# A change to a kernel

A Trainium2 kernel in raw Bass. Each change is traced through the code before it is run; then its result is given, and at the end why.

## The inputs

From the reference program:

~~~python
kernel_name = 'mk_decoder_preln_d1_seqx_r8_5b6403'
~~~

The reference program's inputs, by name, type and shape:

~~~text
x: float32 [32, 128, 128]
ctx_1024: float32 [32, 77, 128]
L0_attn_Wq: float32 [128, 128]
L0_attn_bq: float32 [128]
L0_attn_Wk: float32 [128, 128]
L0_attn_bk: float32 [128]
L0_attn_Wv: float32 [128, 128]
L0_attn_bv: float32 [128]
L0_attn_Wp: float32 [128, 128]
L0_attn_bp: float32 [128]
L0_xattn_Wq: float32 [128, 128]
L0_xattn_bq: float32 [128]
L0_xattn_Wk: float32 [128, 128]
L0_xattn_bk: float32 [128]
L0_xattn_Wv: float32 [128, 128]
L0_xattn_bv: float32 [128]
L0_xattn_Wo: float32 [128, 128]
L0_xattn_bo: float32 [128]
L0_ffn_Wg: float32 [128, 8]
L0_ffn_bg: float32 [8]
L0_ffn_W1: float32 [8, 128, 512]
L0_ffn_b1: float32 [8, 512]
L0_ffn_W2: float32 [8, 512, 128]
L0_ffn_b2: float32 [8, 128]
L0_ffn_gamma: float32 [128]
L0_ffn_beta: float32 [128]
~~~

## The kernel

This version passes the check below. Parts that the changes do not touch are left out, as marked.

~~~python
import concourse.bass as bass
from concourse import mybir
from contextlib import ExitStack
F32 = mybir.dt.float32
F16 = mybir.dt.float16
BF16 = mybir.dt.bfloat16
I32 = mybir.dt.int32
U32 = mybir.dt.uint32
ALU = mybir.AluOpType
ACT = mybir.ActivationFunctionType
AX = mybir.AxisListType
P = 128
SEQS, L, D, LC = 32, 128, 128, 77
H, HD = 16, 8
GS = 4
NG = SEQS // GS
TOK = GS * L
CTOK = GS * LC
NJ, NB = 4, 4
VW = 32
VG = 16
SCALE = 1.0 / 8.0 ** 0.5
EPS = 1e-5
E, HID = 8, 512
NTOK = SEQS * L
TOPK = 2
HC = HID // P
REGION = NTOK + P
ROUND = 8
NT = -(-((NTOK * TOPK) // P + E - 1) // ROUND) * ROUND
# ... lines 31 to 39 stand in the diff
class Step:
    def __init__(self, at, slot, cross):
        self.at, self.slot, self.cross = at, slot, cross
        self.seq = slot - LAG if cross else slot
        self.group, self.i = self.seq // GS, self.seq % GS
        self.keys = LC if cross else L
def steps_of():
    out = []
    for slot in range(SLOTS):
# ... lines 49 to 53 left out
STEPS = steps_of()
NS = len(STEPS)
SELF_STEP = {st.seq: st.at for st in STEPS if not st.cross}
CROSS_STEP = {st.seq: st.at for st in STEPS if st.cross}
def plan():
    items, jobs = {}, {}
    def put(step, turn, name, g):
        items.setdefault((step, turn), []).append((name, g))
    def job(step, what, g):
        jobs.setdefault((step, what), []).append(g)
    for g in range(NG):
# ... lines 65 to 107 stand in the diff
    return ITEMS.get((st.at, j), [])
def jobs_at(step, what):
    return JOBS.get((step, what), [])
FIRST_ITEMS = [(name, g) for g in range(2) for name in ("xnt", "q", "rq", "k", "rk", "v")]
STEP_ITEMS = [it for st in STEPS for j in range(NJ) for it in items_at(st, j)]
TAIL_ITEMS = [(name, NG - 1) for name in ("x3t", "log", "pos")]
ITEM_NO = {it: n for n, it in enumerate(FIRST_ITEMS + STEP_ITEMS + TAIL_ITEMS)}
def item(name, g):
    n = ITEM_NO[(name, g)]
    return n % 2, n // 2 + 1
def decoder_layer(nc, x, ctx_t, w_self, b_self, bp, w_cross, b_cross, bo, wg, bg, w1, b1, w2, b2,
# ... lines 119 to 121 left out
    with stack:
        def sb(name, shape, dt=F32):
            return stack.enter_context(nc.sbuf_tensor(name, shape, dt))
        def pb(name, shape, dt=F32):
            return stack.enter_context(nc.psum_tensor(name, shape, dt))
        def sem(name):
            return stack.enter_context(nc.semaphore(name))
        x_rows = x.rearrange("(g i) l d -> l g i d", i=GS)
        out_rows = out.rearrange("s l d -> l s d")
        routed = nc.dram_tensor("routed", (SPARE + P, PAYW), F32, kind="Internal").ap()
        expert_out = nc.dram_tensor("expert_out", (YROWS + P, D), F32, kind="Internal").ap()
        def parts_in_dram(name, width):
            return nc.dram_tensor(name, (2, P, width), F16, kind="Internal").ap()
        q_parts, k_parts = parts_in_dram("q_parts", TOK), parts_in_dram("k_parts", TOK)
        q2_parts, k2_parts = parts_in_dram("q2_parts", TOK), parts_in_dram("k2_parts", CTOK)
# ... lines 137 to 146 left out
        onesr = sb("onesr", [P, NB, P], BF16)
        idf = sb("idf", [P, P])
# ... lines 149 to 156 stand in the diff
        ebaser, iota8 = etab[:, 0, :], etab[:, 1, :]
# ... lines 158 to 171 stand in the diff
        rpart = sb("rpart", [P, 2, 2, TOK], F16)
        qs = sb("qs", [P, 2, NB, TOK], F16)
        ks = sb("ks", [P, 2, NB, TOK], F16)
        va = sb("va", [P, 2, GS * H * VW + VG])
# ... lines 176 to 184 stand in the diff
        rs2 = sb("rs2", [P, 1])
        xn2 = sb("xn2", [P, 2 * GS, D])
        x2t = sb("x2t", [P, TOK])
        q2part = sb("q2part", [P, 2, TOK], F16)
        q2s = sb("q2s", [P, 2, NB, TOK], F16)
# ... lines 190 to 193 left out
        rden = sb("rden", [P, H])
# ... lines 195 to 202 stand in the diff
        lg = sb("lg", [P, GS, E])
        top = sb("top", [P, GS, 8])
        topi = sb("topi", [P, GS, 8], U32)
        topf = sb("topf", [P, GS, TOPK])
        hot = sb("hot", [P, GS, TOPK, E])
        hotb = sb("hotb", [P, GS, E], BF16)
        gap = sb("gap", [P, GS])
        gexp = sb("gexp", [P, GS])
        gden = sb("gden", [P, GS])
        minus1 = sb("minus1", [P, GS])
        seen = sb("seen", [P, E])
        seenb = sb("seenb", [P, E], BF16)
        gsum = sb("gsum", [P, 2, E])
        slot = sb("slot", [P, GS, E])
        picked = sb("picked", [P, GS, TOPK, E])
        destf = sb("destf", [P, GS, TOPK])
        dest = sb("dest", [P, GS, TOPK], I32)
# ... lines 220 to 253 left out
        S = [pb(f"S{i}", [P, 512]) for i in range(2)]
        ST = [pb(f"ST{i}", [P, 512]) for i in range(2)]
        AV = pb("AV", [P, 512])
        SM = pb("SM", [P, 512])
        W = [pb(f"W{i}", [P, 512]) for i in range(2)]
        SUM = (S[0], S[1], ST[0], ST[1])
        SUMS = AV[:, 0:2 * L]
        PROJ, MAXT, TURNED, ROWS = SM[:, 0:D], SM[:, 0:64].bitcast(BF16), SM[:, 0:2 * L], SM[:, 0:L]
        s_ready = sem("s_ready")
        s_first = sem("s_first")
# ... lines 264 to 275 stand in the diff
        s_nmt = sem("s_nmt")
# ... lines 277 to 280 left out
        s_proj = sem("s_proj")
        s_res = sem("s_res")
# ... lines 283 to 290 left out
        s_raw1 = sem("s_raw1")
# ... lines 292 to 303 left out
        s_xn1 = sem("s_xn1")
        s_parts = sem("s_parts")
        s_x1 = sem("s_x1")
        s_xn2 = sem("s_xn2")
        s_gap = sem("s_gap")
        s_gexp = sem("s_gexp")
        s_keep = [sem(f"s_keep{i}") for i in range(2)]
# ... lines 311 to 321 stand in the diff
        s_out = sem("s_out")
        s_park = {name: sem(f"s_park_{name}") for name in ("q", "k", "q2", "k2")}
        s_rep = {name: sem(f"s_rep_{name}") for name in ("q", "k", "q2", "k2")}
        WARM = 16
# ... lines 326 to 329 left out
        def scat_count(g):
            return 16 * (GS * TOPK * (g + 1) + 1)
# ... lines 332 to 378 left out
        CONSTS = (
            (idb[:, :], ident_bf), (wraw2, w_cross[:, 0:2, :]), (wcross[:, :, :], w_cross[:, 2:4, :]),
            (bcross[:, :], b_cross), (bprow, bp.partition_broadcast(P)), (borow, bo.partition_broadcast(P)),
        ) + tuple((bqk2[32 * b:32 * b + 32, :], by_row(b_cross, 3, b)) for b in range(NB)) + tuple(
            (onesr[32 * j:32 * j + 32, :, :], ones_rows[32 * j:32 * j + 32, j, :, :]) for j in range(NJ))
        LATER = (
            (upperb[:, :], upper), (etab[:, :, :], ebase), (wgs[:, :], wg), (rowid[:, :, :], row_id),
            (bgrow[:, :], bg.partition_broadcast(P)), (b1s[:, :], b1),
# ... lines 387 to 393 stand in the diff
            sp.dma_start(xin[:, 0, :, :], x_rows[:, 0, :, :]).then_inc(s_x[0], 16)
            for dst, src in FIRST:
                sp.dma_start(dst, src).then_inc(s_first, 16)
# ... lines 397 to 410 stand in the diff
                sp.dma_start(ctxb[:, :], ctx_t[:, g * CTOK:(g + 1) * CTOK]).then_inc(s_ctx, 16)
# ... lines 412 to 414 left out
            def spread(name, dram, rows, g, first, last):
                sp.wait_ge(s_park[name], 16 * (g + 1))
                if g >= 2:
                    for k in range(2):
                        sp.wait_ge(s_st[k], NJ // 2 * (last[(g - 2) * GS + GS - 1] + 1))
                for c in range(4):
                    h = c // 2 if first else c % 2
                    sp.dma_start(rows[c::4, :, :], dram[h].rearrange("(b i) n -> i b n", b=NB)).then_inc(s_rep[name], 16)
            def park_q(g):
                sp.wait_ge(s_parts, 2 * g + 1)
                park("q", q_parts, rpart[:, 0, :, :], g)
            def park_k(g):
                sp.wait_ge(s_parts, 2 * g + 2)
                park("k", k_parts, rpart[:, 1, :, :], g)
            def spread_q(g):
# ... lines 430 to 442 stand in the diff
                at = slice(g * GS * D, (g + 1) * GS * D)
                sp.dma_start(xn3all[:, at].rearrange("p (i d) -> p i d", d=D), pay[:, g % 2, :, 0, 0:D]).then_inc(s_keep[g % 2], 16)
            for g in range(2):
                park_q(g)
                park_k(g)
                spread_q(g)
                spread_k(g)
# ... lines 450 to 476 stand in the diff
                    weights(n - 20)
            sp.wait_ge(s_scat, 16)
            sp.dma_start(routed[SPARE:SPARE + P, :], filler[:, :]).then_inc(s_fill, 16)
            sp.wait_ge(s_cnti, 1)
            for e in range(E):
                c = sp.value_load(countsi[0:1, e:e + 1], min_val=0, max_val=NTOK)
                sp.dma_start(routed[bass.ds(c + e * REGION, P), :], filler[:, :]).then_inc(s_fill, 16)
            sp.wait_ge(s_fill, 16 * (E + 1))
            sp.wait_ge(s_scat, scat_count(NG - 1))
            sp.wait_ge(s_tab, 1)
            def load(m, c):
                row = sp.value_load(tab[0:1, 1, bass.ds(m * ROUND + c, 1)], min_val=0, max_val=SPARE)
                sp.dma_start(xr[:, c, :], routed[bass.ds(row, P), :]).then_inc(s_xr[c], 16)
# ... lines 490 to 510 left out
        def _(pe):
            mm = nc.tensor.matmul
# ... lines 513 to 515 left out
            def heads_of(st, j, b):
                rows = slice(32 * j, 32 * j + 32)
# ... lines 518 to 524 left out
            def score(st, p, b):
                q, k = heads_of(st, row_tile(p), b)
                ins = mm(S[p % 2][:, b * st.keys:(b + 1) * st.keys], q, k, start=True, stop=True)
# ... lines 528 to 536 left out
            def shifted(st, m, beside):
# ... lines 538 to 544 left out
                def part(j, b):
                    rows = slice(32 * j, 32 * j + 32)
                    return rows, ST[j % 2][0:st.keys, b * L:(b + 1) * L]
                pair = (2 * m, 2 * m + 1)
                for b in range(NB):
                    for j in pair:
                        rows, o = part(j, b)
# ... lines 552 to 554 left out
                    for j in pair:
                        rows, o = part(j, b)
                        q, k = heads_of(st, j, b)
                        ins = mm(o, k, q, start=False, stop=True)
# ... lines 559 to 562 left out
            def values(st, m):
# ... lines 564 to 577 left out
            def maxima_turned(st):
                pe.wait_ge(s_max, NJ * st.at + NJ)
                if st.at >= 3:
                    pe.wait_ge(s_res, st.at - 2)
                tr(MAXT, nmp[:, st.at % 2, :, :].rearrange("p j c -> p (j c)"), idb[:, :]).then_inc(s_maxt, 1)
            def sums_turned(st):
# ... lines 584 to 586 left out
                else:
                    pe.wait_ge(s_res, st.at)
# ... lines 589 to 593 left out
                tr(ROWS, onorm[:, :, :].rearrange("p h c -> p (h c)"), idf[:, :]).then_inc(s_rows, 1)
# ... lines 595 to 601 stand in the diff
                if c > 1:
                    pe.wait_ge(s_wf[bank], c - 1)
                if name == "xnt":
                    pe.wait_ge(s_xn1, g * GS + GS)
                    for i in range(GS):
                        last = tr(w[:, i * L:(i + 1) * L], xn1[:, i, :], idf[:, :])
# ... lines 608 to 655 left out
            def dense(n, bank):
                some = onesr[:, :, :].rearrange("p b c -> p (b c)")
                for _ in range(n):
                    mm(bank, idb[:, :], some[:, 0:bank.shape[1]], start=True, stop=True)
# ... lines 660 to 685 left out
            pe.wait_ge(s_bvb, 2)
# ... lines 687 to 694 stand in the diff
                if st.at == 0:
# ... lines 696 to 699 left out
            values(STEPS[-1], 1)
# ... lines 701 to 758 left out
        def _(act):
# ... lines 760 to 776 left out
            def rows_out(st):
                act.wait_ge(s_rows, st.at + 1)
                if st.at:
                    act.wait_ge(s_proj, st.at)
                move(onormt[:, :], ROWS, s_onormt)
            def high_part(g, k):
                act.wait_ge(s_sum, 2 * g + k + 1)
                if g:
                    act.wait_ge(s_park["q" if k == 0 else "k"], 16 * g)
                act.activation(rpart[:, k, 0, :], ra[:, k, :], ACT.Copy).then_inc(s_rhi, 1)
            def work(name, g):
                bank, c = item(name, g)
# ... lines 789 to 791 left out
                act.wait_ge(s_w[bank], c)
                if name == "xnt":
                    move(xnt[:, :], w[:, :], s_wf[bank])
                elif name == "v":
                    move(va[:, g % 2, VG:].rearrange("p (n c) -> p n c", c=VW)[:, :, 0:HD],
                         w[:, :].rearrange("p (n c) -> p n c", c=HD), s_wf[bank])
                elif name == "k2":
                    if g:
                        act.wait_ge(s_park["k2"], 16 * g)
# ... lines 801 to 807 stand in the diff
                    move(x2t[:, :], w[:, :], s_wf[bank])
                elif name == "q2":
                    if g:
                        act.wait_ge(s_park["q2"], 16 * g)
                    act.activation(q2part[:, 0, :], w[:, :], ACT.Identity, bias=bqk2[:, 0:1]).then_inc(s_q2hi, 1)
                elif name == "x3t":
                    move(xn3t[:, :], w[:, :], s_wf[bank])
                    act.activation(pay[:, g % 2, :, 1, 0:D], pay[:, g % 2, :, 0, 0:D], ACT.Copy).then_inc(s_copy, 1)
            def gate(g):
                act.wait_ge(s_gap, g + 1)
                act.activation(gexp[:, :], gap[:, :], ACT.Exp).then_inc(s_gexp, 1)
            def step(st):
# ... lines 820 to 826 left out
                if after:
# ... lines 828 to 843 stand in the diff
            act.wait_ge(s_first, 16 * len(FIRST))
# ... lines 845 to 847 left out
            for name, g in FIRST_ITEMS:
                if name == "v":
                    act.wait_ge(s_set, SET_STEPS)
# ... lines 851 to 888 left out
        def _(dve):
            V = nc.vector
            dve.wait_ge(s_ready, 1)
            def bias_rows():
                dve.wait_ge(s_const, 16 * len(CONSTS))
# ... lines 894 to 912 stand in the diff
                if p == 0 and st.at >= 2:
                    dve.wait_ge(s_maxt, st.at - 1)
                V.tensor_reduce(nmp[:, st.at % 2, row_tile(p), 0:NB], S[p % 2][:, 0:NB * st.keys].rearrange("p (b k) -> p b k", b=NB),
                                AX.X, ALU.max, negate=True).then_inc(s_max, 1)
            def norm_rows(st):
# ... lines 918 to 920 left out
                o = TURNED.rearrange("p (h c) -> p h c", c=VG)
                V.reciprocal(rden[:, :], o[:, :, HD:HD + 1].rearrange("p h c -> p (h c)")).then_inc(s_rden, 1)
                dve.wait_ge(s_rden, st.at + 1)
# ... lines 924 to 940 stand in the diff
                dve.wait_ge(s_res, n + 1)
                V.bn_stats(st2[:, n % 2, :], row_of(st)).then_inc(s_raw2, 1)
# ... lines 943 to 945 left out
                V.bn_aggr(mv2[:, n % 2, :], st2[:, n % 2, :]).then_inc(s_x1, 1)
            def work(name, g):
                bank, c = item(name, g)
                w = W[bank]
                w3 = w[:, :].rearrange("p (i l) -> p i l", i=GS)
                if name in ("q", "rq", "k", "rk"):
                    n = ("q", "rq", "k", "rk").index(name)
                    table, to = (sinb, rb) if n % 2 else (cosb, ra)
                    dve.wait_ge(s_w[bank], c)
                    if n % 2 == 0 and g:
                        dve.wait_ge(s_parts, 2 * (g - 1) + n // 2 + 1)
                    V.scalar_tensor_tensor(
                        to[:, n // 2, :].rearrange("p (i l) -> p i l", i=GS), w3, bqk[:, n:n + 1],
                        table[:, :].unsqueeze(1).to_broadcast([P, GS, L]), ALU.add, ALU.mult).then_inc(s_wf[bank], 1)
# ... lines 960 to 976 left out
            def routed_step(g, n, ins, alone=False, wait=True):
                ins.then_inc(s_route, 1)
                if wait and alone:
                    dve.wait_ge(s_route, g * CHOOSE + n)
                elif wait:
                    dve.wait_ge(s_route, g * CHOOSE + n)
            def choose(g, w, bank, c):
                dve.wait_ge(s_w[bank], c)
                V.tensor_tensor(lg[:, :, :], w[:, 0:GS * E].rearrange("p (i e) -> p i e", e=E),
                                bgrow[:, :].unsqueeze(1).to_broadcast([P, GS, E]), ALU.add).then_inc(s_wf[bank], 1)
                dve.wait_ge(s_wf[bank], c)
# ... lines 988 to 991 left out
            def mark(g):
                n = 2 * GS
                dve.wait_ge(s_route, g * CHOOSE + n)
                routed_step(g, n + 1, V.tensor_copy(topf[:, :, :], topi[:, :, 0:TOPK]))
                routed_step(g, n + 2, V.tensor_tensor(
                    hot[:, :, :, :], iota8.unsqueeze(1).unsqueeze(1).to_broadcast([P, GS, TOPK, E]),
# ... lines 998 to 1026 stand in the diff
                    maxima(after, 0)
                    maxima(after, 1)
                if last:
                    residual(last)
                for g in jobs_at(st.at, "mark"):
# ... lines 1032 to 1054 left out
            for name, g in FIRST_ITEMS:
                if (name, g) == ("xnt", 1):
                    statistics(1)
                    normed_group(1)
# ... lines 1059 to 1064 stand in the diff
            for st in STEPS:
                step(st)
# ... lines 1067 to 1070 left out
            residual_statistics(STEPS[-1])
            for name, g in TAIL_ITEMS:
# ... lines 1073 to 1079 stand in the diff
                ins.then_inc(s_tabs, 1)
                nt += 1
                dve.wait_ge(s_tabs, nt)
# ... lines 1083 to 1147 left out
            def chunk_out(n):
# ... lines 1149 to 1156 left out
                V.tensor_tensor(x2all[:, at], xn3all[:, at], x2all[:, at], ALU.add).then_inc(s_fin, 1)
# ... lines 1158 to 1163 left out
        def _(pool):
# ... lines 1165 to 1167 left out
            def set_up():
                G.memset(va[:, :, :], 0.0).then_inc(s_set, 1)
# ... lines 1170 to 1199 stand in the diff
                    pool.wait_ge(s_wf[bank], c)
                G.tensor_tensor(ra[:, k, :], ra[:, k, :], rb[:, k, :], ALU.add).then_inc(s_sum, 1)
            def low_part(g, k):
                pool.wait_ge(s_rhi, 2 * g + k + 1)
                G.tensor_tensor(rpart[:, k, 1, :], ra[:, k, :], rpart[:, k, 0, :], ALU.subtract).then_inc(s_parts, 1)
            def norm_instance(st):
                n = st.at
                mean, var = mv2[:, n % 2, 0:1], mv2[:, n % 2, 1:2]
                pool.wait_ge(s_x1, n + 1)
                G.tensor_scalar(ve2[:, :], var, EPS, None, ALU.add).then_inc(s_nrm2, 1)
                pool.wait_ge(s_nrm2, 2 * n + 1)
# ... lines 1211 to 1219 stand in the diff
                        if g == 0:
                            pool.wait_ge(s_none, 4)
                        if g >= 2:
                            pool.wait_ge(s_scat, scat_count(g - 2))
# ... lines 1224 to 1290 stand in the diff
                turned(0, k)
                low_part(0, k)
            norm_group(1)
# ... lines 1294 to 1312 stand in the diff
            pool.wait_ge(s_fill, 16 * (E + 1))
            for n in range(CHUNKS):
                r = x2all[:, n * FC * D:(n + 1) * FC * D].rearrange("p (s d) -> p s d", d=D)
                G.tensor_tensor(r, r, betar[:, :].unsqueeze(1).to_broadcast([P, FC, D]), ALU.add).then_inc(s_xb, 1)
            def turn(m, c, has):
                if has(0):
# ... lines 1319 to 1322 left out
                    pool.indirect_dma_start(
                        out=expert_out,
                        out_offset=bass.IndirectOffsetOnAxis(ap=xr[:, c % ROUND, D + 1:D + 2].bitcast(U32), axis=0),
                        in_=yw[:, c % 4, :], in_offset=None, bounds_check=YROWS - 1, oob_is_err=False).then_inc(s_sc[c % 4], 16)
            expert_turns(pool, turn)
            def inverse_deviations(n):
                at = slice(n * FC, (n + 1) * FC)
                pool.wait_ge(s_nmean, n + 1)
                G.tensor_scalar(rsf[:, 1, at], mvf[:, at, 1], EPS, None, ALU.add).then_inc(s_rsf, 1)
                pool.wait_ge(s_rsf, 2 * n + 1)
                G.tensor_tensor(rsf[:, 0, at], rsf[:, 1, at], halff[:, at], ALU.pow).then_inc(s_rsf, 1)
# ... lines 1334 to 1344 left out
def layout(inputs):
# ... lines 1346 to 1379 left out
    rows = np.zeros((P, NJ, NB, P), bf16)
# ... lines 1381 to 1405 left out
~~~

## The check

Each version is built for the chip and then run in the instruction-level simulator with its race detector on. The run must end, and the outputs must be finite and agree with the reference within bounds. A version can fail by a data race, a semaphore race, a deadlock, NaN or inf, wrong values, a read of memory that it has not written, or a refusal by the build. The simulator fills memory that was never written with NaN and refuses most reads of bytes that still belong to an earlier tile.

## Change 1, to the kernel above

~~~diff
--- before.py
+++ after.py
@@ -31,9 +31,10 @@
 PAYW = D + 2
 SPARE = E * REGION
 YROWS = TOPK * NTOK
-LAG = 10
+LAG = 12
 AHEAD = 2
-RING = 12
+RING = 14
+XB = 4
 SLOTS = SEQS + LAG
 NORM = 3
 LATE = 55
@@ -65,43 +66,52 @@
         own = SELF_STEP[g * GS + GS - 1]
         if g >= 2:
             free = SELF_STEP[(g - 2) * GS + GS - 1]
-            job(free - 3, "statistics", g)
-            job(free - 2, "normed", g)
-            put(free - 1, 2, "xnt", g)
-            for j, name in enumerate(("q", "rq", "k", "rk")):
-                put(free, j, name, g)
-            job(free, "turned", g)
-            job(free + 1, "halved", g)
-            put(free + 1, 3, "v", g)
-            job(free + 3, "add_bias", g)
-        turned = own + NORM
+            made = free if g >= 4 else free - 3
+            xnt = made - 1 if g >= 4 else made
+            if g >= 3:
+                job(xnt - 3, "statistics", g)
+                job(xnt - 2, "normed", g)
+            put(xnt, 1 if g >= 4 else 0, "xnt", g)
+            for k, names in enumerate((("q", "rq"), ("k", "rk"))):
+                put(made + k, 1, names[0], g)
+                put(made + k, 3, names[1], g)
+                job(made + k, "sum", (g, k))
+                job(made + k + 1, "high", (g, k))
+                job(made + k + 2, "low", (g, k))
+                job(made + k + 2, ("park_q", "park_k")[k], g)
+            job(max(free, made + 3), "spread", g)
+            put(free + 3 if g >= 4 else free + 2, 3, "v", g)
+        if g + 4 < NG:
+            job(own + 2, "load_x", g + 4)
+        need = CROSS_STEP[g * GS] - AHEAD
         free = CROSS_STEP[(g - 2) * GS + GS - 1] + 1 if g >= 2 else 0
-        asked = max(turned + 1, free)
-        keys = asked if g >= 2 else turned - 2
-        put(turned, 2, "x2t", g)
-        put(asked, 0, "q2", g)
-        put(keys, 2, "k2", g)
-        put(keys + 1, 2, "v2", g)
-        job(asked, "rows_q2", g)
-        job(keys, "rows_k2", g)
-        job(keys + 1, "load_ctx", g + 1)
+        asked, keys = min(own + 6, need - 3), min(own + 10, need - 3) if g else 3
+        values = min(own + 11, need - 1) if g else 5
+        put(own + 4, 1, "x2t", g)
+        put(asked, 1, "q2", g)
+        put(keys, 2 if keys == asked else 1, "k2", g)
+        put(values, 1, "v2", g)
+        job(asked, "park_q2", g)
+        job(keys, "park_k2", g)
+        job(max(asked, free), "spread_q2", g)
+        job(max(keys, free), "spread_k2", g)
+        job(values, "load_ctx", g + 1)
         last = CROSS_STEP[g * GS + GS - 1]
-        chosen = last + NORM
+        job(last + NORM, "keep", g)
         if last >= LATE:
-            put(chosen, 0, "x3t", g)
-            put(chosen, 2, "log", g)
-            chosen += 1
+            put(last + 3, 0, "x3t", g)
+            put(last + 3, 2, "log", g)
+            chosen = last + 4
         else:
-            put(chosen, 3, "x3t", g)
-            put(chosen + 1, 1, "log", g)
-            chosen += 2
-        job(last + NORM, "keep", g)
+            put(last + 4, 1, "x3t", g)
+            put(last + 5, 3, "log", g)
+            chosen = last + 6
         if chosen < NS:
             job(chosen, "mark", g)
-            put(chosen, 1, "pos", g)
-            job(chosen, "place", g)
-            job(chosen + 1, "scatter", g)
-            job(chosen + 2, "scatter", g)
+            put(chosen, 3, "pos", g)
+            job(chosen, "count", g)
+            for i in range(GS):
+                job(chosen + 1 + i if last >= LATE else last + 8 + i, "scatter", (g, i))
     return items, jobs
 ITEMS, JOBS = plan()
 def items_at(st, j):
@@ -149,8 +159,8 @@
         idb = sb("idb", [P, P], BF16)
         upperb = sb("upperb", [P, P], BF16)
         onesb = sb("onesb", [P, P], BF16)
-        cself = sb("cself", [P, D])
-        ccross = sb("ccross", [P, D])
+        c3 = sb("c3", [P, 2, D], BF16)
+        three_ones = sb("three_ones", [P, P], BF16)
         wgs = sb("wgs", [P, E])
         bgrow = sb("bgrow", [P, E])
         etab = sb("etab", [P, 2, E])
@@ -158,14 +168,13 @@
         rowid = sb("rowid", [P, SEQS, TOPK], I32)
         half = sb("half", [P, GS])
         free_mark = sb("free_mark", [P, 1])
-        xin = sb("xin", [P, 2, GS, D])
+        xin = sb("xin", [P, XB, GS, D])
         ctxb = sb("ctxb", [P, CTOK])
         st1 = sb("st1", [P, GS, 6])
         mv1 = sb("mv1", [P, GS, 2])
         rs1 = sb("rs1", [P, GS])
         ve1 = sb("ve1", [P, GS])
         xn1 = sb("xn1", [P, GS, D])
-        xc = sb("xc", [P, 2, GS, D])
         xnt = sb("xnt", [P, TOK])
         ra = sb("ra", [P, 2, TOK])
         rb = sb("rb", [P, 2, TOK])
@@ -176,9 +185,7 @@
         k2part = sb("k2part", [P, 2, CTOK], F16)
         k2s = sb("k2s", [P, 2, NB, CTOK], F16)
         va2 = sb("va2", [P, 2, GS * H * VW + VG])
-        X1S = 2
-        x1 = sb("x1", [P, X1S, D])
-        x1c = sb("x1c", [P, RING, D])
+        x1 = sb("x1", [P, RING, D])
         st2 = sb("st2", [P, 2, 6])
         mv2 = sb("mv2", [P, 2, 2])
         ve2 = sb("ve2", [P, 1])
@@ -195,8 +202,9 @@
         onorm = sb("onorm", [P, H, HD])
         onormt = sb("onormt", [P, L])
         x2all = sb("x2all", [P, SEQS * D])
-        raw = x2all[:, 0:10 * D].rearrange("p (k d) -> p k d", d=D)
+        raw = x2all[:, 0:12 * D].rearrange("p (k d) -> p k d", d=D)
         wraw, wraw2, bprow, borow, bvb = raw[:, 0:4, :], raw[:, 4:6, :], raw[:, 6, :], raw[:, 7, :], raw[:, 8:10, :]
+        cfull = raw[:, 10:12, :]
         xn3all = sb("xn3all", [P, SEQS * D])
         xn3t = sb("xn3t", [P, TOK])
         pay = sb("pay", [P, 2, GS, TOPK, PAYW])
@@ -264,12 +272,11 @@
         s_const = sem("s_const")
         s_later = sem("s_later")
         s_set2 = sem("s_set2")
-        s_x = [sem(f"s_xin{i}") for i in range(2)]
+        s_x = [sem(f"s_xin{i}") for i in range(XB)]
         s_ctx = sem("s_ctx")
         s_set = sem("s_set")
         s_perm = sem("s_perm")
         s_cb = sem("s_cb")
-        s_xfree = sem("s_xfree")
         s_S = [sem(f"s_S{i}") for i in range(2)]
         s_max = sem("s_max")
         s_maxt = sem("s_maxt")
@@ -311,11 +318,10 @@
         s_edges = sem("s_edges")
         s_pay = sem("s_pay")
         s_rowid = sem("s_rowid")
+        s_counted = sem("s_counted")
         s_place = sem("s_place")
-        s_last = sem("s_last")
         s_seen = sem("s_seen")
         s_copy = sem("s_copy")
-        s_x1c = sem("s_x1c")
         s_none = sem("s_none")
         s_hot = sem("s_hot")
         s_scat = sem("s_scat")
@@ -387,7 +393,8 @@
             (b2row[:, :], b2.rearrange("e d -> (e d)").partition_broadcast(P)),
             (gammar[:, :], gamma.partition_broadcast(P)), (betar[:, :], beta.partition_broadcast(P)),
         )
-        SET_STEPS = 5
+        SET_STEPS = 9
+        C3 = 9
         block = stack.enter_context(nc.Block())
         @block.sync
         def _(sp):
@@ -397,14 +404,16 @@
             sp.dma_start(xin[:, 1, :, :], x_rows[:, 1, :, :]).then_inc(s_x[1], 16)
             for dst, src in CONSTS:
                 sp.dma_start(dst, src).then_inc(s_const, 16)
+            for g in (2, 3):
+                sp.dma_start(xin[:, g, :, :], x_rows[:, g, :, :]).then_inc(s_x[g], 16)
             def weights(e):
                 at = slice(e * HID, (e + 1) * HID)
                 sp.dma_start(w1s[:, at], w1[e, :, :]).then_inc(s_wts, 16)
                 sp.dma_start(w2s[:, at].rearrange("p (c d) -> p c d", d=D),
                              w2[e, :, :].rearrange("(c p) d -> p c d", p=P)).then_inc(s_wts, 16)
             def load_x(g):
-                sp.wait_ge(s_xfree, g - 1)
-                sp.dma_start(xin[:, g % 2, :, :], x_rows[:, g, :, :]).then_inc(s_x[g % 2], 16)
+                sp.wait_ge(s_res, SELF_STEP[(g - XB) * GS + GS - 1] + 1)
+                sp.dma_start(xin[:, g % XB, :, :], x_rows[:, g, :, :]).then_inc(s_x[g % XB], 16)
             def load_ctx(g):
                 bank, c = item("v2", g - 1)
                 sp.wait_ge(s_w[bank], c)
@@ -430,13 +439,15 @@
                 spread("q", q_parts, qs[:, g % 2, :, :], g, True, SELF_STEP)
             def spread_k(g):
                 spread("k", k_parts, ks[:, g % 2, :, :], g, False, SELF_STEP)
-            def rows_q2(g):
+            def park_q2(g):
                 sp.wait_ge(s_q2lo, g + 1)
                 park("q2", q2_parts, q2part[:, :, :], g)
-                spread("q2", q2_parts, q2s[:, g % 2, :, :], g, True, CROSS_STEP)
-            def rows_k2(g):
+            def park_k2(g):
                 sp.wait_ge(s_k2lo, g + 1)
                 park("k2", k2_parts, k2part[:, :, :], g)
+            def spread_q2(g):
+                spread("q2", q2_parts, q2s[:, g % 2, :, :], g, True, CROSS_STEP)
+            def spread_k2(g):
                 spread("k2", k2_parts, k2s[:, g % 2, :, :], g, False, CROSS_STEP)
             def keep(g):
                 sp.wait_ge(s_xn2, CROSS_STEP[g * GS + GS - 1] + 1)
@@ -450,27 +461,29 @@
                 if g == 0:
                     sp.dma_start(ctxb[:, :], ctx_t[:, 0:CTOK]).then_inc(s_ctx, 16)
                     sp.dma_start(edges[:, :], tile_edge).then_inc(s_edges, 16)
-            for g in range(2, 4):
-                load_x(g)
             for dst, src in LATER:
                 sp.dma_start(dst, src).then_inc(s_later, 16)
             for n in range(NS + NORM):
-                for g in jobs_at(n, "turned"):
+                for g in jobs_at(n, "park_q"):
                     park_q(g)
-                for g in jobs_at(n, "halved"):
+                for g in jobs_at(n, "park_k"):
                     park_k(g)
+                for g in jobs_at(n, "park_q2"):
+                    park_q2(g)
+                for g in jobs_at(n, "park_k2"):
+                    park_k2(g)
+                for g in jobs_at(n, "spread"):
                     spread_q(g)
                     spread_k(g)
-                for g in jobs_at(n, "rows_q2"):
-                    rows_q2(g)
-                for g in jobs_at(n, "rows_k2"):
-                    rows_k2(g)
+                for g in jobs_at(n, "spread_q2"):
+                    spread_q2(g)
+                for g in jobs_at(n, "spread_k2"):
+                    spread_k2(g)
                 for g in jobs_at(n, "load_ctx"):
                     if g < NG:
                         load_ctx(g)
-                for g in jobs_at(n, "add_bias"):
-                    if g + 2 < NG:
-                        load_x(g + 2)
+                for g in jobs_at(n, "load_x"):
+                    load_x(g)
                 for g in jobs_at(n, "keep"):
                     keep(g)
                 if 20 <= n < 20 + E:
@@ -595,7 +608,10 @@
             def projected(st):
                 pe.wait_ge(s_onormt, st.at + 1)
                 w = wcross[:, 1, :] if st.cross else wself[:, 1, :]
-                mm(PROJ, onormt[:, :], w, start=True, stop=True).then_inc(s_proj, 1)
+                if st.at == 0:
+                    pe.wait_ge(s_cb, C3)
+                mm(PROJ, onormt[:, :], w, start=True, stop=False)
+                mm(PROJ, three_ones[0:96, :], c3[0:96, int(st.cross), :], start=False, stop=True).then_inc(s_proj, 1)
             def work(name, g):
                 bank, c = item(name, g)
                 w = W[bank]
@@ -687,8 +703,8 @@
             mm(S[0][:, 0:D], bvb[:, 0, :], wself[:, 1, :], start=True, stop=True).then_inc(s_cbp, 1)
             mm(S[1][:, 0:D], bvb[:, 1, :], wcross[:, 1, :], start=True, stop=True).then_inc(s_cbp, 1)
             pe.wait_ge(s_set, SET_STEPS)
+            dense(WARM, ST[0][:, :])
             pe.wait_ge(s_cb, 2)
-            dense(WARM, ST[0][:, :])
             for st in STEPS[0:AHEAD]:
                 for m in range(2):
                     scores(st, m)
@@ -801,7 +817,7 @@
                     act.activation(k2part[:, 0, :], w[:, 0:CTOK], ACT.Identity, bias=bqk2[:, 1:2]).then_inc(s_k2hi, 1)
                 elif name == "v2":
                     if g == 0:
-                        act.wait_ge(s_set2, 2)
+                        act.wait_ge(s_set2, 4)
                     move(va2[0:LC, g % 2, VG:].rearrange("p (n c) -> p n c", c=VW)[:, :, 0:HD],
                          w[0:LC, :].rearrange("p (n c) -> p n c", c=HD), s_wf[bank])
                 elif name == "x2t":
@@ -828,16 +844,14 @@
                     maxima_out(after)
                 background(st, 0)
                 background(st, 1)
-                for g in jobs_at(st.at, "halved"):
-                    high_part(g, 1)
                 exps(st, 2)
                 exps(st, 3)
                 for g in jobs_at(st.at, "mark"):
                     gate(g)
+                for g, k in jobs_at(st.at, "high"):
+                    high_part(g, k)
                 background(st, 2)
                 background(st, 3)
-                for g in jobs_at(st.at, "turned"):
-                    high_part(g, 0)
             def background(st, j):
                 for name, g in items_at(st, j):
                     work(name, g)
@@ -894,19 +908,34 @@
                 V.tensor_scalar(bvb[:, 0, :], idf[:, :], 0.0, bself[:, 4:5], ALU.mult, ALU.add).then_inc(s_bvb, 1)
                 V.tensor_scalar(bvb[:, 1, :], idf[:, :], 0.0, bcross[:, 2:3], ALU.mult, ALU.add).then_inc(s_bvb, 1)
                 dve.wait_ge(s_cbp, 2)
-                V.tensor_tensor(cself[:, :], S[0][:, 0:D], bprow, ALU.add).then_inc(s_cb, 1)
-                V.tensor_tensor(ccross[:, :], S[1][:, 0:D], borow, ALU.add).then_inc(s_cb, 1)
+                n = 0
+                def did(ins):
+                    nonlocal n
+                    n += 1
+                    ins.then_inc(s_cb, 1)
+                    dve.wait_ge(s_cb, n)
+                V.tensor_tensor(cfull[:, 0, :], S[0][:, 0:D], bprow, ALU.add).then_inc(s_cb, 1)
+                V.tensor_tensor(cfull[:, 1, :], S[1][:, 0:D], borow, ALU.add).then_inc(s_cb, 1)
+                n = 2
+                dve.wait_ge(s_cb, 2)
+                did(V.tensor_copy(c3[:, :, :], cfull))
+                for rows in (slice(32, 64), slice(64, 96)):
+                    for quarter in range(rows.start // 32, 3):
+                        part = slice(32 * quarter, 32 * quarter + 32)
+                        did(V.tensor_tensor(cfull[part], cfull[part], c3[part, :, :], ALU.subtract))
+                        did(V.tensor_copy(c3[part, :, :], cfull[part]))
+                assert n == C3
             def statistics(g):
-                dve.wait_ge(s_x[g % 2], (g // 2) * 16 + 16)
+                dve.wait_ge(s_x[g % XB], (g // XB) * 16 + 16)
                 for i in range(GS):
-                    V.bn_stats(st1[:, i, :], xin[:, g % 2, i, :]).then_inc(s_raw1, 1)
+                    V.bn_stats(st1[:, i, :], xin[:, g % XB, i, :]).then_inc(s_raw1, 1)
                 dve.wait_ge(s_raw1, g * GS + GS)
                 for i in range(GS):
                     V.bn_aggr(mv1[:, i, :], st1[:, i, :]).then_inc(s_st1, 1)
             def normed_group(g):
                 dve.wait_ge(s_nrm1, g * 2 + 2)
                 for i in range(GS):
-                    V.tensor_scalar(xn1[:, i, :], xin[:, g % 2, i, :], mv1[:, i, 0:1], rs1[:, i:i + 1],
+                    V.tensor_scalar(xn1[:, i, :], xin[:, g % XB, i, :], mv1[:, i, 0:1], rs1[:, i:i + 1],
                                     ALU.subtract, ALU.mult).then_inc(s_xn1, 1)
             def maxima(st, p):
                 dve.wait_ge(s_S[p % 2], NJ // 2 * st.at + p // 2 + 1)
@@ -924,17 +953,14 @@
                 V.tensor_tensor(onorm[:, :, :], o[:, :, 0:HD],
                                 rden[:, :].unsqueeze(2).to_broadcast([P, H, HD]), ALU.mult).then_inc(s_onorm, 1)
             def row_of(st):
-                return x2all[:, st.seq * D:(st.seq + 1) * D] if st.cross else x1[:, st.seq % X1S, :]
+                return x2all[:, st.seq * D:(st.seq + 1) * D] if st.cross else x1[:, st.seq % RING, :]
             def residual(st):
                 dve.wait_ge(s_proj, st.at + 1)
                 if st.cross:
-                    dve.wait_ge(s_x1c, st.seq + 1)
-                    more = x1c[:, st.seq % RING, :]
+                    dve.wait_ge(s_res, SELF_STEP[st.seq] + 1)
+                    more = x1[:, st.seq % RING, :]
                 else:
-                    dve.wait_ge(s_xfree, st.group + 1)
-                    if st.seq >= X1S:
-                        dve.wait_ge(s_x1c, st.seq - X1S + 1)
-                    more = xc[:, st.group % 2, st.i, :]
+                    more = xin[:, st.group % XB, st.i, :]
                 V.tensor_tensor(row_of(st), PROJ, more, ALU.add).then_inc(s_res, 1)
             def residual_statistics(st):
                 n = st.at
@@ -998,29 +1024,30 @@
                     topf[:, :, :].unsqueeze(3).to_broadcast([P, GS, TOPK, E]), ALU.is_equal))
                 V.tensor_tensor(hotb[:, :, :], hot[:, :, 0, :], hot[:, :, 1, :], ALU.add).then_inc(s_hot, 1)
                 V.tensor_tensor(gap[:, :], top[:, :, 1], top[:, :, 0], ALU.subtract).then_inc(s_gap, 1)
+            PLACE = 4
             def place(g, w, bank, c):
+                n = PLACE * g
+                def did(ins):
+                    nonlocal n
+                    n += 1
+                    ins.then_inc(s_place, 1)
+                    dve.wait_ge(s_place, n)
+                own = pay[:, g % 2, :, :, :]
+                dve.wait_ge(s_gexp, g + 1)
+                did(V.tensor_scalar(gden[:, :], gexp[:, :], 1.0, None, ALU.add))
+                did(V.reciprocal(own[:, :, 0, D], gden[:, :]))
+                V.tensor_tensor(own[:, :, 1, D], gexp[:, :], own[:, :, 0, D], ALU.mult).then_inc(s_rowid, 1)
+                V.tensor_copy(own[:, :, :, D + 1].bitcast(I32), rowid[:, g * GS:(g + 1) * GS, :]).then_inc(s_rowid, 1)
                 dve.wait_ge(s_w[bank], c)
                 V.tensor_tensor(slot[:, :, :], w[:, 0:GS * E].rearrange("p (i e) -> p i e", e=E),
                                 ebaser.unsqueeze(1).to_broadcast([P, GS, E]), ALU.add).then_inc(s_wf[bank], 1)
-                V.tensor_copy(pay[:, g % 2, :, :, D + 1].bitcast(I32), rowid[:, g * GS:(g + 1) * GS, :]).then_inc(s_rowid, 1)
-            def place_last():
-                n = 0
-                def did(ins):
-                    nonlocal n
-                    n += 1
-                    ins.then_inc(s_last, 1)
-                    dve.wait_ge(s_last, n)
-                bank, c = item("pos", NG - 1)
                 dve.wait_ge(s_wf[bank], c)
                 did(V.tensor_tensor(picked[:, :, :, :], hot[:, :, :, :],
                                     slot[:, :, :].unsqueeze(2).to_broadcast([P, GS, TOPK, E]), ALU.mult))
                 did(V.tensor_reduce(destf[:, :, :], picked[:, :, :, :], AX.X, ALU.add))
-                dve.wait_ge(s_scat, scat_count(NG - 2))
-                V.tensor_copy(dest[:, :, :], destf[:, :, :])
-                dve.wait_ge(s_gexp, NG)
-                did(V.tensor_scalar(gden[:, :], gexp[:, :], 1.0, None, ALU.add))
-                did(V.reciprocal(pay[:, (NG - 1) % 2, :, 0, D], gden[:, :]))
-                V.tensor_tensor(pay[:, (NG - 1) % 2, :, 1, D], gexp[:, :], pay[:, (NG - 1) % 2, :, 0, D], ALU.mult).then_inc(s_pay, 1)
+                if g:
+                    dve.wait_ge(s_scat, scat_count(g - 1))
+                V.tensor_copy(dest[:, :, :], destf[:, :, :]).then_inc(s_pay, 1)
             def step(st):
                 after, before, last = near(st, AHEAD), near(st, -1), near(st, -2)
                 if after:
@@ -1059,6 +1086,8 @@
                 work(name, g)
             bias_rows()
             dve.wait_ge(s_set, SET_STEPS)
+            statistics(2)
+            normed_group(2)
             for st in STEPS[0:AHEAD]:
                 for p in range(NJ):
                     maxima(st, p)
@@ -1073,7 +1102,6 @@
                 if name == "pos":
                     mark(g)
                 work(name, g)
-            place_last()
             nt = 0
             def did(ins):
                 nonlocal nt
@@ -1170,30 +1198,29 @@
                 G.memset(minus1[:, :], -1.0).then_inc(s_set, 1)
                 G.memset(halff[:, :], -0.5).then_inc(s_set, 1)
                 G.memset(nmp[:, :, :, :], 0.0).then_inc(s_set, 1)
-                pool.wait_ge(s_set, 4)
+                G.memset(three_ones[:, :], 0.0).then_inc(s_set, 1)
+                pool.wait_ge(s_set, 5)
+                for k in range(3):
+                    G.memset(three_ones[32 * k:32 * k + 1, :], 1.0).then_inc(s_set, 1)
+                    pool.wait_ge(s_set, 6 + k)
                 G.memset(va[:, :, VG:].rearrange("p r (n c) -> p r n c", c=VW)[:, :, :, HD], 1.0).then_inc(s_set, 1)
             def set_up_later():
                 pool.dma_start(filler[:, :], fill).then_inc(s_scat, 16)
                 G.memset(onesb[:, :], 1.0).then_inc(s_none, 1)
+                G.memset(seen[:, :], 0.0).then_inc(s_none, 1)
                 G.memset(seenb[:, :], 0.0).then_inc(s_none, 1)
-                G.memset(seen[:, :], 0.0).then_inc(s_none, 1)
                 G.memset(pay[:, :, :, :, :], 0.0).then_inc(s_none, 1)
-                G.memset(va2[:, :, :], 0.0).then_inc(s_set2, 1)
                 pool.wait_ge(s_none, 4)
-                pool.wait_ge(s_set2, 1)
-                G.memset(va2[:, :, VG:].rearrange("p r (n c) -> p r n c", c=VW)[:, :, :, HD], 1.0).then_inc(s_set2, 1)
                 G.tensor_copy(seenb[:, :], seen[:, :]).then_inc(s_seen, 1)
+            def set_up_values(k):
+                G.memset(va2[:, k, :], 0.0).then_inc(s_set2, 1)
+                pool.wait_ge(s_set2, 2 * k + 1)
+                G.memset(va2[:, k, VG:].rearrange("p (n c) -> p n c", c=VW)[:, :, HD], 1.0).then_inc(s_set2, 1)
             def norm_group(g):
                 pool.wait_ge(s_st1, g * GS + GS)
                 G.tensor_scalar(ve1[:, :], mv1[:, :, 1], EPS, None, ALU.add).then_inc(s_nrm1, 1)
                 pool.wait_ge(s_nrm1, g * 2 + 1)
                 G.tensor_tensor(rs1[:, :], ve1[:, :], half[:, :], ALU.pow).then_inc(s_nrm1, 1)
-            def add_bias(g):
-                pool.wait_ge(s_xn1, g * GS + GS)
-                if g >= 2:
-                    pool.wait_ge(s_x1, SELF_STEP[(g - 2) * GS + GS - 1] + 1)
-                G.tensor_tensor(xc[:, g % 2, :, :], xin[:, g % 2, :, :], cself[:, :].unsqueeze(1).to_broadcast([P, GS, D]),
-                                ALU.add).then_inc(s_xfree, 1)
             def turned(g, k):
                 for name in (("q", "rq"), ("k", "rk"))[k]:
                     bank, c = item(name, g)
@@ -1211,9 +1238,8 @@
                 G.tensor_tensor(rs2[:, :], ve2[:, :], half[:, 0:1], ALU.pow).then_inc(s_nrm2, 1)
                 pool.wait_ge(s_nrm2, 2 * n + 2)
                 if not st.cross:
-                    G.tensor_scalar(xn2[:, st.seq % (2 * GS), :], x1[:, st.seq % X1S, :], mean, rs2[:, :],
+                    G.tensor_scalar(xn2[:, st.seq % (2 * GS), :], x1[:, st.seq % RING, :], mean, rs2[:, :],
                                     ALU.subtract, ALU.mult).then_inc(s_xn2, 1)
-                    G.tensor_tensor(x1c[:, st.seq % RING, :], x1[:, st.seq % X1S, :], ccross[:, :], ALU.add).then_inc(s_x1c, 1)
                 else:
                     if st.i == 0:
                         g = st.group
@@ -1224,67 +1250,45 @@
                             pool.wait_ge(s_keep[g % 2], 16 * (g // 2))
                     G.tensor_scalar(pay[:, st.group % 2, st.i, 0, 0:D], x2all[:, st.seq * D:(st.seq + 1) * D], mean, rs2[:, :],
                                     ALU.subtract, ALU.mult).then_inc(s_xn2, 1)
-            PLACE = 10
-            def place_tokens(g):
-                n = 0
-                def did(ins):
-                    nonlocal n
-                    n += 1
-                    ins.then_inc(s_place, 1)
-                    pool.wait_ge(s_place, g * PLACE + n)
-                own = pay[:, g % 2, :, :, :]
-                pool.wait_ge(s_gexp, g + 1)
-                did(G.tensor_scalar(gden[:, :], gexp[:, :], 1.0, None, ALU.add))
-                did(G.tensor_tensor(own[:, :, 0, D], gden[:, :], minus1[:, :], ALU.pow))
-                did(G.tensor_tensor(own[:, :, 1, D], gexp[:, :], own[:, :, 0, D], ALU.mult))
+            def count(g):
                 bank, c = item("pos", g)
                 pool.wait_ge(s_wf[bank], c)
-                pool.wait_ge(s_rowid, g + 1)
+                G.tensor_tensor(gsum[:, :, :], hotb[:, 0:2, :], hotb[:, 2:4, :], ALU.add).then_inc(s_counted, 1)
+                for k in range(2):
+                    pool.wait_ge(s_counted, 3 * g + k + 1)
+                    G.tensor_tensor(seen[:, :], seen[:, :], gsum[:, k, :], ALU.add).then_inc(s_counted, 1)
+                pool.wait_ge(s_counted, 3 * g + 3)
+                G.tensor_copy(seenb[:, :], seen[:, :]).then_inc(s_seen, 1)
+            def scatter(g, i):
+                pool.wait_ge(s_pay, g + 1)
+                pool.wait_ge(s_rowid, 2 * g + 2)
                 pool.wait_ge(s_copy, g + 1)
-                did(G.tensor_tensor(gsum[:, :, :], hotb[:, 0:2, :], hotb[:, 2:4, :], ALU.add))
-                did(G.tensor_tensor(seen[:, :], seen[:, :], gsum[:, 0, :], ALU.add))
-                did(G.tensor_tensor(seen[:, :], seen[:, :], gsum[:, 1, :], ALU.add))
-                G.tensor_copy(seenb[:, :], seen[:, :]).then_inc(s_seen, 1)
-                did(G.tensor_tensor(picked[:, :, :, :], hot[:, :, :, :],
-                                    slot[:, :, :].unsqueeze(2).to_broadcast([P, GS, TOPK, E]), ALU.mult))
-                did(G.tensor_tensor(picked[:, :, :, 0:4], picked[:, :, :, 0:4], picked[:, :, :, 4:8], ALU.add))
-                did(G.tensor_tensor(picked[:, :, :, 0:2], picked[:, :, :, 0:2], picked[:, :, :, 2:4], ALU.add))
-                did(G.tensor_tensor(destf[:, :, :], picked[:, :, :, 0], picked[:, :, :, 1], ALU.add))
-                if g:
-                    pool.wait_ge(s_scat, scat_count(g - 1))
-                G.tensor_copy(dest[:, :, :], destf[:, :, :]).then_inc(s_pay, 1)
-                assert n == PLACE
-            def scatter(g, some):
-                pool.wait_ge(s_pay, g + 1)
-                for i in some:
-                    for k in range(TOPK):
-                        pool.indirect_dma_start(
-                            out=routed, out_offset=bass.IndirectOffsetOnAxis(ap=dest[:, i, k:k + 1].bitcast(U32), axis=0),
-                            in_=pay[:, g % 2, i, k, :], in_offset=None, bounds_check=SPARE - 1, oob_is_err=False).then_inc(s_scat, 16)
+                for k in range(TOPK):
+                    pool.indirect_dma_start(
+                        out=routed, out_offset=bass.IndirectOffsetOnAxis(ap=dest[:, i, k:k + 1].bitcast(U32), axis=0),
+                        in_=pay[:, g % 2, i, k, :], in_offset=None, bounds_check=SPARE - 1, oob_is_err=False).then_inc(s_scat, 16)
             def step(st):
                 n = st.at
                 for g in jobs_at(n, "normed"):
                     norm_group(g)
                 if n < LATE and near(st, -NORM):
                     norm_instance(near(st, -NORM))
-                for g in jobs_at(n, "halved"):
-                    low_part(g, 1)
-                for g in jobs_at(n, "add_bias"):
-                    add_bias(g)
-                for g in jobs_at(n, "turned"):
-                    turned(g, 0)
-                    low_part(g, 0)
-                    turned(g, 1)
-                for g in jobs_at(n, "place"):
-                    place_tokens(g)
-                for g in jobs_at(n, "scatter"):
-                    scatter(g, (0, 1) if g not in begun else (2, 3))
-                    begun.add(g)
+                for g, k in jobs_at(n, "low"):
+                    low_part(g, k)
+                for g, i in jobs_at(n, "scatter"):
+                    scatter(g, i)
+                if n in (1, 2):
+                    set_up_values(n - 1)
+                if n == 3:
+                    set_up_later()
+                for g, k in jobs_at(n, "sum"):
+                    turned(g, k)
+                for g in jobs_at(n, "count"):
+                    count(g)
                 if n >= LATE:
                     if n == LATE:
                         norm_instance(near(st, -NORM))
                     norm_instance(near(st, -2))
-            begun = set()
             set_up()
             norm_group(0)
             for k in range(2):
@@ -1294,19 +1298,17 @@
             for k in range(2):
                 turned(1, k)
                 low_part(1, k)
-            pool.wait_ge(s_cb, 2)
-            for g in range(2):
-                add_bias(g)
-            set_up_later()
+            norm_group(2)
             for st in STEPS:
                 step(st)
-            scatter(NG - 2, (0,))
+            scatter(NG - 2, 0)
             norm_instance(STEPS[-2])
-            scatter(NG - 2, (1, 2))
+            scatter(NG - 2, 1)
+            scatter(NG - 2, 2)
             norm_instance(STEPS[-1])
-            scatter(NG - 2, (3,))
-            pool.wait_ge(s_copy, NG)
-            scatter(NG - 1, range(GS))
+            scatter(NG - 2, 3)
+            for i in range(GS):
+                scatter(NG - 1, i)
             pool.wait_ge(s_x1, NS)
             for k in range(2):
                 pool.wait_ge(s_keep[k], 16 * NG // 2)
~~~

### Trace

1. The hunks, in order.
 - Constants: `LAG` 10→12, `RING` 12→14, `XB = 4`.
 - `plan()`: new steps and turns for most items and jobs; scatter jobs become `(g, i)`.
 - SBUF: `cself`, `ccross`, `xc`, `x1c` go; `c3`, `three_ones`, wider `xin` and `x1` come; `cfull` lies in `raw[10:12]`.
 - Semaphores: `s_xfree`, `s_x1c`, `s_last` go; `s_counted` and two more `s_x` come. `SET_STEPS` is 9, `C3` is 9.
 - SP: `load_x` waits on `s_res`; parks and spreads are split.
 - PE: `projected` adds a second matmul; `dense` moves before the `s_cb` wait.
 - ACT: `s_set2` wait is 4; `high` jobs.
 - DVE: `c3` split, `statistics(2)`, `residual` from `xin`/`x1`; `place` runs wholly on DVE.
 - Pool: set-up split, `count`, `scatter(g, i)`, order of `step`, tail.

2. Set-up counts. `s_set` gets `va`, `minus1`, `halff`, `nmp`, `three_ones` = 5, then waits 6, 7, 8 follow rows 0, 32, 64, and the last memset makes 9. `SET_STEPS` agrees, and all of `three_ones[0:96]` is written before PE passes `s_set` 9.

3. Does the `c3` split count to 9? Two adds, one copy = 3. Rows 32..64 run quarters 1 and 2: 4 more, 7. Rows 64..96 run quarter 2: 2 more, 9. Quarter 0 holds the high part, quarter 1 the first remainder, quarter 2 the second. Every chained operation waits through `did`. PE waits `s_cb` 9 before the projection of step 0. The two matmuls on PROJ carry start=True then start=False, so by the Trainium skill's PSUM page the second accumulates where the first set the bits. `cfull` occupies the rows of sequences 10 and 11 in `x2all`, written far later by the same engine. This closes.

4. Space: `xin` grows 4096 bytes, `xc` frees 4096; `x1` at 14*512 equals the old 2*512 + 12*512; `cself` and `ccross` free 1024 against 768 added. No growth.

5. Do `xin` and `x1` get overwritten early? `load_x(4)` sits at step 5 and waits `s_res` ≥ SELF_STEP[3]+1 = 4; the statistics, normalising and residual reads are all on DVE before that residual. For `x1`, sequence 14 reuses the row of sequence 0, whose cross residual comes first on DVE (steps computed next). The cross residual waits `s_res` for the self one. Closed.

6. Step numbers. The body of `steps_of` is left out, but `Step` and the slot tests give self for slot < 32 and cross for slot ≥ 12. Slots 0..11 use steps 0..11; slots 12..31 use two each, steps 12..51; slots 32..43 use 52..63. With self first, cross of sequence c ≤ 19 is at 13+2c, else at c+32. Last cross step of each group: 19, 27, 35, 43, 51, 55, 59, 63.

7. Early items. For g=2, `made` = 0: xnt at (0,0), q (0,1), rq (0,3), k and rk in step 1; `statistics(2)` and `norm_group(2)` run beforehand, matching `if g >= 3`. For g=3, statistics at step 1, normed at 2, xnt at 4. `xn1` is overwritten only after DVE has waited for q of group 2, later on PE than the transposes. `rpart` is guarded by `s_park`. `va2` memsets at steps 1 and 2 give `s_set2` 4 before v2(0) at step 5.

8. Is `hotb` or `seen` raced after the move? `count(4)` is at Pool step 57, ahead of that step's norm of sequence 23 in the LATE branch; that norm feeds x3t(5), the log item and then `mark(5)`, so the overwrite is ordered behind it. `set_up_later` at step 3 precedes the first cross norm at 16, which also waits `s_none` 4.

9. Scatter placement, `chosen + 1 + i if last >= LATE else last + 8 + i`.
 - g=0: last 19, steps 27..30; group 1 starts at 35. No overlap.
 - g=3: last 43, steps 51..54; group 4 starts at 59.
 - g=4: last 51 < 55, chosen 57, scatters at 59, 60, 61, 62.
 - g=5: last 55 ≥ LATE, chosen 59, scatters at 60, 61, 62, 63.
 So groups 4 and 5 overlap. Group 4's last scatter, at 62, is two steps behind the first of group 5.

10. Can that overlap proceed with one `dest` buffer? `place(5)` on DVE runs `dve.wait_ge(s_scat, scat_count(g - 1))` before `V.tensor_copy(dest...).then_inc(s_pay, 1)`. `scat_count(4)` = 16*(8*5+1) = 656. `scatter(5, 0)` on Pool begins with `pool.wait_ge(s_pay, 6)`.
 At Pool step 60 the job list, filled in order of g, is (4,1) then (5,0). Issued by then: filler 1, groups 0..3 32 DMAs, (4,0) and (4,1) 4 DMAs: 37, giving at most 592. The remaining 64 come from (4,2) at 61 and (4,3) at 62, behind the wait in Pool's own stream.
 Pool waits for `s_pay` 6, DVE waits for `s_scat` 656, and only Pool can raise it. This is a cycle.

11. Does the hidden order within a slot matter? With cross first, group 4's last step is 50, its scatters 58..61, and group 5 still starts at 60; (4,3) at 61 is still behind (5,0). At step 60 then 39 DMAs are issued, 624 < 656. The cycle stands. No other printed increment of `s_scat` exists; the filler at step 3 is already counted. With `LAG` 10 group 4 would end at 49 and (4,3) would share step 60 ahead of (5,0), so the cycle depends on the new lag.

12. Later places: the tail scatters group 6 fully before group 7, and group 6's `place` at step 63 needs group 5's scatters at 60..63 only, so that part is in order.

13. Weighing: the set-up, the ring buffers and the `c3` arithmetic close on printed waits. The scatter order of groups 4 and 5 gives a circular wait on every schedule, independent of timing. The forecast is that the run stops near step 60, with Pool on `s_pay` and DVE on `s_scat`, and the other engines starved behind them. A race in an unseen line would be met earlier, but nothing printed shows one.

Verdict before the run: it deadlocks (chance of passing: 4 in 100).

### Result

The version deadlocked.

~~~text
DeadlockException: Deadlock detected!
simulate(): machine quiescent with 9 timeline(s) still parked — deadlock:
  Core 0: PL waits for an instruction of its own.
  The program has branches, so an instruction said to be still to come may never run.
  Core 0: PL is stuck at I-14323 (EventSemaphore, just before kernel.py:1251): s_scat (Sem165) is 528 and must be >= 656. PL I-14330 (DMACopy, kernel.py:1267) would add 16, but comes 4 instructions after this wait, on the same engine; 31 more instructions would add to it.
  Core 0: SP is stuck at I-446 (DMACopy, kernel.py:455): s_xn2 (Sem151) is 56 and must be >= 60. PL I-14324 (TensorScalarPtr, kernel.py:1251) would add 1, but comes 1 instruction after I-14323, where PL is stuck; 7 more instructions would add to it.
  Core 0: DVE is stuck at I-12540 (TensorCopy, kernel.py:1050): s_scat (Sem165) is 528 and must be >= 656. PL I-14330 (DMACopy, kernel.py:1267) would add 16, but comes 4 instructions after I-14323, where PL is stuck; 31 more instructions would add to it.
  Core 0: PE is stuck at I-6891 (Matmult, kernel.py:595): s_res (Sem123) is 58 and must be >= 59. DVE I-12548 (TensorTensor, kernel.py:964) would add 1, but comes 5 instructions after I-12540, where DVE is stuck; 5 more instructions would add to it.
  Core 0: ACT is stuck at I-9682 (Activation, kernel.py:779): s_maxt (Sem116) is 61 and must 
~~~

## Trying a fix

PL stands in `norm_instance` at `pool.wait_ge(s_scat, scat_count(g - 2))`: 656 is `scat_count(4)`, so it is the first cross norm of group 6. That is instance 56 (its `s_xn2` is 56), done at Pool step 58. 528 is 16*33: filler and groups 0 to 3. The line `last + 8 + i` puts group 4's scatters at 59 to 62, behind this wait on Pool; steps 9 to 11 of the trace name a later cycle. DVE's 656 is `place(5)`; SP and PE starve; ACT's entry is cut. Group 5 slips too: instance 60 is normed at step 62, but `(5, 3)` is at 63. A repair can issue all scatters of g by step `CROSS_STEP[(g + 2) * GS] + 2`. Weakening the waits instead would race on `pay` and `dest`.

~~~diff
--- before.py
+++ after.py
@@ -112,5 +112,8 @@
             job(chosen, "count", g)
             for i in range(GS):
-                job(chosen + 1 + i if last >= LATE else last + 8 + i, "scatter", (g, i))
+                when = chosen + 1 + i if last >= LATE else last + 8 + i
+                if g + 2 < NG:
+                    when = min(when, CROSS_STEP[(g + 2) * GS] + 2)
+                job(when, "scatter", (g, i))
     return items, jobs
 ITEMS, JOBS = plan()
~~~

Group 4 scatters wholly at step 58 and group 5 at 60, 61, 62, 62, each ahead of the norm that waits for it, since `scatter` precedes the late norms. `place(4)` belongs to step 57, so `s_pay` 5 does not need Pool step 58; `place(5)` then gets 656. Groups 0 to 3 keep their steps and the counts stay. The remaining risk is a fault in the last steps or the tail that the stop hid, which seems small. Chance of passing: 85 in 100.

The patched version gave wrong values.

~~~text
output 0 (32, 128, 128): relative error 8.349e-02 (under 2e-2 is asked for); farthest at (9, 86, 101): 1.0945916175842285 for -2.1490638256073
~~~

### A second try, on top of the first

The first fault is gone: the run now ends, and another fault that the stop hid shows. The farthest value, (9, 86, 101), is in sequence 9, group 2. `plan()` puts `v` of group 2 at `free + 2` turn 3, with `free` = 3: (5, 3). For group 3, `free` is 7, so `made` = `xnt` = 4, and its `xnt` comes at (4, 0). There is one `xnt` buffer, so the values of sequences 8 to 11 are projected from group 3's rows. Every access is ordered, so no race is reported. The change's `made` line set it off. Later groups are sound: `v` of 3, 4, 5 at 9, 14, 21 against the next `xnt` at 10, 17, 25. A repair can put group 3's `xnt` after (5, 3); moving `v` earlier could overwrite `va` too soon.

~~~diff
--- before.py
+++ after.py
@@ -67,5 +67,5 @@
         if g >= 2:
             free = SELF_STEP[(g - 2) * GS + GS - 1]
-            made = free if g >= 4 else free - 3
+            made = free if g >= 4 else free - 1 if g == 3 else free - 3
             xnt = made - 1 if g >= 4 else made
             if g >= 3:
~~~

Group 3's `xnt` moves to (6, 0), behind `v` of group 2 at (5, 3) on PE. Statistics go to step 3, normalising to 4, the sums to 6 and 7, the low parts to 8 and 9, and the spreads to 9. Sequence 12 is step 12, scored `AHEAD` 2 steps earlier, so one step of slack remains and no cycle appears. Risks are a tie to a left-out line or a second wrong value; both seem modest. Chance of passing: 85 in 100.

The patched version passed the check.

The runs confirm that the deadlock is gone and that group 3's later `xnt` brings the values within bounds; the patched version was not run on a chip. Both patches cure their faults and keep every wait. They give up some spreading: group 4's scatters share step 58, `(5, 2)` and `(5, 3)` share step 62, and group 3's projections start two steps later. Group 5's half was never tested alone. Moving group 2's `v` back to (4, 3), where the kernel before the change had it, would not have been enough, since group 3's `xnt` at (4, 0) comes ahead of it. The second try also rests on left-out lines: the matmuls by which PE's `work` reads `xnt` for `v` are not printed, and the passing run fits that reading.

## Why change 1 failed

Pool issues its stream in order, as the message and the code show, so a wait there must not need a DMA that stands behind it. Before the change, with `LAG` 10, `chosen + 1` and `chosen + 2` ended group 4's scatters by step 56 and group 5's by 61, ahead of those norms. A chip would hang too, since nothing else raises `s_scat`.

The second rule concerns values: a single buffer may be refilled only after its last reader in program order, and semaphores that order every access do not supply that. Before the change `v` of group 2 stood at (4, 3) and `xnt` of group 3 at (6, 2). A chip would compute the same wrong values.

The trace in hindsight. The verdict was right, but by a cycle that the run never reached. Step 9 found the late scatters; step 10 then tied them to `scatter(5, 0)` and not to the payload wait in `norm_instance`. Step 13's "stops near step 60, with Pool on `s_pay`" is false: Pool stops in step 58 on `s_scat`. Step 10's 592 is never reached.

Step 10's cycle holds by arithmetic, not by a run of its own: DVE's half appears in the message, Pool's half does not. The patched version lacks it, as group 4's scatters end at 58. Step 12 checked only `place` and missed group 7's wait for 784 at step 62, with (5,3) at 63.

Step 7 placed group 3's `xnt` at 4 and checked `xn1`, but never set it against group 2's `v` at (5, 3), the last reader of `xnt`. Step 13 then weighed only a race beside the deadlock, so the forecast left out the wrong values. Step 6 rested on the left-out body of `steps_of`; the printed 56 and 528 fit it.

To carry over. When a schedule moves jobs on an in-order engine, compute for every wait on a recycled buffer, here the `pay` slot two groups back as well as `dest`, the step of the wait, the step of the last increment it needs, and their order within a step. For a single buffer such as `xnt`, also set each refill against the last reader of the old contents: a refill that is ordered but too early gives wrong values and no race.
